# Software-pipelined step order for the fused embedding lookup, pair-interaction and MLP kernel: transposes of the next tile and the MLP of the previous tile spread between eight gram parts, with renumbered transpose-bank uses, simpler progress semaphores and a longer one-hot ring

A Trainium2 kernel in raw Bass, reviewed for correctness before it was run.

## The reference

~~~python
import numpy as np
import jax
import jax.numpy as jnp
def _softmax(x, axis=-1):
    return jax.nn.softmax(x, axis=axis)
def _gelu(x):
    return jax.nn.gelu(x, approximate=True)
def _silu(x):
    return jax.nn.silu(x)
def _sigmoid(x):
    return jax.nn.sigmoid(x)
def _layernorm(x, axis=-1, eps=1e-05):
    m = jnp.mean(x, axis=axis, keepdims=True)
    v = jnp.var(x, axis=axis, keepdims=True)
    return (x - m) / jnp.sqrt(v + eps)
def _scatter_add(tgt, idx, src, axis=0):
    return tgt.at[idx].add(src)
def _segment_sum(src, seg, n):
    return jax.ops.segment_sum(src, seg, n)
kernel_name = 'mk_dlrm_tower_d1_rec_r8_dbd913'
def setup_inputs(seed: int=0):
    np.random.seed(seed)
    _w = jnp.asarray
    def _rec_inputs():
        import jax
        import jax.numpy as jnp
        _tk = jax.random.key(seed)
        ids = jnp.stack([jax.random.randint(jax.random.fold_in(_tk, 200 + f), (2048,), 0, v, jnp.int32) for f, v in enumerate([12500, 1250, 12500, 125000, 12500, 12500, 1000, 12500, 1000, 1250, 12500, 1000, 1000, 1000, 1000, 1250, 1250, 1250, 1250, 1250, 1250, 1000, 1000, 1250, 1000, 1000])], axis=1)
        tbl_0 = 0.05 * jax.random.normal(jax.random.fold_in(_tk, 500 + 0), (12500, 128), jnp.float32)
        tbl_1 = 0.05 * jax.random.normal(jax.random.fold_in(_tk, 500 + 1), (1250, 128), jnp.float32)
        tbl_2 = 0.05 * jax.random.normal(jax.random.fold_in(_tk, 500 + 2), (12500, 128), jnp.float32)
        tbl_3 = 0.05 * jax.random.normal(jax.random.fold_in(_tk, 500 + 3), (125000, 128), jnp.float32)
        tbl_4 = 0.05 * jax.random.normal(jax.random.fold_in(_tk, 500 + 4), (12500, 128), jnp.float32)
        tbl_5 = 0.05 * jax.random.normal(jax.random.fold_in(_tk, 500 + 5), (12500, 128), jnp.float32)
        tbl_6 = 0.05 * jax.random.normal(jax.random.fold_in(_tk, 500 + 6), (1000, 128), jnp.float32)
        tbl_7 = 0.05 * jax.random.normal(jax.random.fold_in(_tk, 500 + 7), (12500, 128), jnp.float32)
        tbl_8 = 0.05 * jax.random.normal(jax.random.fold_in(_tk, 500 + 8), (1000, 128), jnp.float32)
        tbl_9 = 0.05 * jax.random.normal(jax.random.fold_in(_tk, 500 + 9), (1250, 128), jnp.float32)
        tbl_10 = 0.05 * jax.random.normal(jax.random.fold_in(_tk, 500 + 10), (12500, 128), jnp.float32)
        tbl_11 = 0.05 * jax.random.normal(jax.random.fold_in(_tk, 500 + 11), (1000, 128), jnp.float32)
        tbl_12 = 0.05 * jax.random.normal(jax.random.fold_in(_tk, 500 + 12), (1000, 128), jnp.float32)
        tbl_13 = 0.05 * jax.random.normal(jax.random.fold_in(_tk, 500 + 13), (1000, 128), jnp.float32)
        tbl_14 = 0.05 * jax.random.normal(jax.random.fold_in(_tk, 500 + 14), (1000, 128), jnp.float32)
        tbl_15 = 0.05 * jax.random.normal(jax.random.fold_in(_tk, 500 + 15), (1250, 128), jnp.float32)
        tbl_16 = 0.05 * jax.random.normal(jax.random.fold_in(_tk, 500 + 16), (1250, 128), jnp.float32)
        tbl_17 = 0.05 * jax.random.normal(jax.random.fold_in(_tk, 500 + 17), (1250, 128), jnp.float32)
        tbl_18 = 0.05 * jax.random.normal(jax.random.fold_in(_tk, 500 + 18), (1250, 128), jnp.float32)
        tbl_19 = 0.05 * jax.random.normal(jax.random.fold_in(_tk, 500 + 19), (1250, 128), jnp.float32)
        tbl_20 = 0.05 * jax.random.normal(jax.random.fold_in(_tk, 500 + 20), (1250, 128), jnp.float32)
        tbl_21 = 0.05 * jax.random.normal(jax.random.fold_in(_tk, 500 + 21), (1000, 128), jnp.float32)
        tbl_22 = 0.05 * jax.random.normal(jax.random.fold_in(_tk, 500 + 22), (1000, 128), jnp.float32)
        tbl_23 = 0.05 * jax.random.normal(jax.random.fold_in(_tk, 500 + 23), (1250, 128), jnp.float32)
        tbl_24 = 0.05 * jax.random.normal(jax.random.fold_in(_tk, 500 + 24), (1000, 128), jnp.float32)
        tbl_25 = 0.05 * jax.random.normal(jax.random.fold_in(_tk, 500 + 25), (1000, 128), jnp.float32)
        _rk = jax.random.fold_in(_tk, 7)
        r_dense_x = -0.000514642 + 1.00011 * jax.random.normal(jax.random.fold_in(_rk, 101), (2048, 128), jnp.float32)
        W_top1 = 0.0456912 * jax.random.normal(jax.random.fold_in(_tk, 801), (479, 512), jnp.float32)
        W_top2 = 0.0441942 * jax.random.normal(jax.random.fold_in(_tk, 802), (512, 256), jnp.float32)
        W_top3 = 0.0625 * jax.random.normal(jax.random.fold_in(_tk, 803), (256, 1), jnp.float32)
        b_top1 = jnp.zeros((512,), jnp.float32)
        b_top2 = jnp.zeros((256,), jnp.float32)
        return (r_dense_x, ids, tbl_0, tbl_1, tbl_2, tbl_3, tbl_4, tbl_5, tbl_6, tbl_7, tbl_8, tbl_9, tbl_10, tbl_11, tbl_12, tbl_13, tbl_14, tbl_15, tbl_16, tbl_17, tbl_18, tbl_19, tbl_20, tbl_21, tbl_22, tbl_23, tbl_24, tbl_25, W_top1, b_top1, W_top2, b_top2, W_top3)
    r_dense_x, ids, tbl_0, tbl_1, tbl_2, tbl_3, tbl_4, tbl_5, tbl_6, tbl_7, tbl_8, tbl_9, tbl_10, tbl_11, tbl_12, tbl_13, tbl_14, tbl_15, tbl_16, tbl_17, tbl_18, tbl_19, tbl_20, tbl_21, tbl_22, tbl_23, tbl_24, tbl_25, W_top1, b_top1, W_top2, b_top2, W_top3 = _rec_inputs()
    def _L0_rec_setup():
        import jax, jax.numpy as jnp
        import numpy as np
        F = 26
        D = 128
        B = 2048
        _TRIU_I, _TRIU_J = np.triu_indices(F + 1, k=1)
        _TRIU_I = jnp.asarray(_TRIU_I)
        _TRIU_J = jnp.asarray(_TRIU_J)
        key = jax.random.key(seed)
        k1, k2 = jax.random.split(key)
        sparse_x = jax.random.normal(k1, (B, F, D), dtype=jnp.float32)
        dense_x = jax.random.normal(k2, (B, D), dtype=jnp.float32)
        return {'sparse_x': sparse_x, 'dense_x': dense_x}
    _L0_rec_all = _L0_rec_setup()
    _L0_rec_in = {k: v for k, v in _L0_rec_all.items() if k in ()}
    del _L0_rec_all
    return {'r_dense_x': r_dense_x, 'ids': ids, 'tbl_0': tbl_0, 'tbl_1': tbl_1, 'tbl_2': tbl_2, 'tbl_3': tbl_3, 'tbl_4': tbl_4, 'tbl_5': tbl_5, 'tbl_6': tbl_6, 'tbl_7': tbl_7, 'tbl_8': tbl_8, 'tbl_9': tbl_9, 'tbl_10': tbl_10, 'tbl_11': tbl_11, 'tbl_12': tbl_12, 'tbl_13': tbl_13, 'tbl_14': tbl_14, 'tbl_15': tbl_15, 'tbl_16': tbl_16, 'tbl_17': tbl_17, 'tbl_18': tbl_18, 'tbl_19': tbl_19, 'tbl_20': tbl_20, 'tbl_21': tbl_21, 'tbl_22': tbl_22, 'tbl_23': tbl_23, 'tbl_24': tbl_24, 'tbl_25': tbl_25, 'W_top1': W_top1, 'b_top1': b_top1, 'W_top2': W_top2, 'b_top2': b_top2, 'W_top3': W_top3}
def reference(r_dense_x, ids, tbl_0, tbl_1, tbl_2, tbl_3, tbl_4, tbl_5, tbl_6, tbl_7, tbl_8, tbl_9, tbl_10, tbl_11, tbl_12, tbl_13, tbl_14, tbl_15, tbl_16, tbl_17, tbl_18, tbl_19, tbl_20, tbl_21, tbl_22, tbl_23, tbl_24, tbl_25, W_top1, b_top1, W_top2, b_top2, W_top3):
    import jax
    import jax.numpy as jnp
    def _L0_rec_ref(sparse_x, dense_x):
        import jax, jax.numpy as jnp
        import numpy as np
        F = 26
        D = 128
        B = 2048
        _TRIU_I, _TRIU_J = np.triu_indices(F + 1, k=1)
        _TRIU_I = jnp.asarray(_TRIU_I)
        _TRIU_J = jnp.asarray(_TRIU_J)
        combined = jnp.concatenate([sparse_x, dense_x[:, None, :]], axis=1)
        interact = jnp.einsum('bfd,bgd->bfg', combined, combined)
        return interact[:, _TRIU_I, _TRIU_J]
    e = jnp.stack([tbl_0[ids[:, 0]], tbl_1[ids[:, 1]], tbl_2[ids[:, 2]], tbl_3[ids[:, 3]], tbl_4[ids[:, 4]], tbl_5[ids[:, 5]], tbl_6[ids[:, 6]], tbl_7[ids[:, 7]], tbl_8[ids[:, 8]], tbl_9[ids[:, 9]], tbl_10[ids[:, 10]], tbl_11[ids[:, 11]], tbl_12[ids[:, 12]], tbl_13[ids[:, 13]], tbl_14[ids[:, 14]], tbl_15[ids[:, 15]], tbl_16[ids[:, 16]], tbl_17[ids[:, 17]], tbl_18[ids[:, 18]], tbl_19[ids[:, 19]], tbl_20[ids[:, 20]], tbl_21[ids[:, 21]], tbl_22[ids[:, 22]], tbl_23[ids[:, 23]], tbl_24[ids[:, 24]], tbl_25[ids[:, 25]]], axis=1)
    z = _L0_rec_ref(e, r_dense_x)
    z = z.reshape(z.shape[0], -1)
    h = jnp.concatenate([z, r_dense_x], axis=1)
    h = jnp.maximum(h @ W_top1 + b_top1, 0.0)
    h = jnp.maximum(h @ W_top2 + b_top2, 0.0)
    y = h @ W_top3
    return y
_drawn_inputs = setup_inputs
def setup_inputs(seed=0):
    import zlib
    import numpy as np
    out = dict(_drawn_inputs(seed))
    spreads = {'b_top1': (0.0, 0.1), 'b_top2': (0.0, 0.1)}
    factors = {}
    for name, (base, spread) in spreads.items():
        noise = np.random.default_rng([zlib.crc32(name.encode()), seed]).standard_normal(out[name].shape)
        drawn = base * np.exp(spread * noise) if base else spread * noise
        out[name] = jnp.asarray(drawn.astype(out[name].dtype))
    for name, factor in factors.items():
        out[name] = (out[name] * factor).astype(out[name].dtype)
    return out
~~~

## The kernel before

This version passed the check below.

~~~python
from contextlib import ExitStack
import numpy as np
import concourse.bass as bass
from concourse import mybir
from concourse.alu_op_type import AluOpType as ALU
ACT = mybir.ActivationFunctionType
F32 = mybir.dt.float32
F32R = mybir.dt.float32r
I32 = mybir.dt.int32
P = 128
B = 2048
D = 128
F = 26
TILES = B // P
CT = 2
CHUNKS = TILES // CT
CS = CT * P
Q = 32
QUADS = P // Q
ONE_HOT = [6, 8, 11, 12, 13, 14, 21, 22]
GATHERED = [f for f in range(F) if f not in ONE_HOT]
NO, NG = len(ONE_HOT), len(GATHERED)
ROWS = 1000
KT = 8
RP = ROWS // KT
DENSE = 26
ORDER = GATHERED + [DENSE] + ONE_HOT
NF = F + 1
NROW = NG + 1
GROUP = 4
GROUPS = [list(range(g, min(g + GROUP, NROW))) for g in range(0, NROW, GROUP)]
NGR = len(GROUPS)
GS = NF - 1
PK = (NF - 1) // 2
PAIRS = PK * NF
ZT = [(s, min(P, PAIRS - s)) for s in range(0, PAIRS, P)]
H1, H2 = 512, 256
T1, T2 = H1 // P, H2 // P
OH_RING = 8
UNITS = NO * KT
TR_USES = NO + CT * NGR
Z_AT = 3
assert UNITS % OH_RING == 0 and PAIRS == NF * (NF - 1) // 2
def build(nc, t_, out):
    ctx = ExitStack()
    with ctx:
        def sb(name, shape, dt=F32):
            return ctx.enter_context(nc.sbuf_tensor(name, shape, dt))
        def pb(name, shape):
            return ctx.enter_context(nc.psum_tensor(name, shape, F32))
        def sem(name):
            return ctx.enter_context(nc.semaphore(name))
        gather_ids = [sb(f"gather_ids{t}", [P, F], I32) for t in range(CT)]
        rows = [sb(f"rows{t}", [P, NROW, D]) for t in range(CT)]
        xt = [sb(f"xt{t}", [P, P, NF]) for t in range(CT)]
        dense_t = [sb(f"dense_t{t}", [P, P]) for t in range(CT)]
        onehot_ids = sb("onehot_ids", [P, NO, CS], I32)
        ids_f = sb("ids_f", [P, NO, CS])
        onehot = sb("onehot", [P, OH_RING, CS], F32R)
        raw = [sb(f"raw{i}", [P, KT, D]) for i in range(2)]
        table = sb("table", [P, NO, 2, KT, D], F32R)
        row_no_i = sb("row_no_i", [P, KT], I32)
        row_no = sb("row_no", [P, KT])
        ident = sb("ident", [P, P])
        lower = sb("lower", [P, PK, PK])
        zs = sb("zs", [P, GS, Q])
        packed = sb("packed", [P, PK, NF])
        zt = sb("zt", [P, len(ZT), P])
        h1 = sb("h1", [P, T1, P])
        h2 = sb("h2", [P, T2, P])
        w1 = sb("w1", [P, len(ZT) + 1, H1])
        w2 = sb("w2", [P, T1, H2])
        cols = sb("cols", [P, T1 + T2 + T2])
        y = sb("y", [P, TILES])
        ps_tr = [pb(f"ps_tr{i}", [P, 512]) for i in range(2)]
        ps_gram = [pb(f"ps_gram{t}", [P, Q, Q]) for t in range(CT)]
        ps_zt = pb("ps_zt", [P, 512])
        ps_mlp = pb("ps_mlp", [P, 512])
        ps_y = ps_zt[:, len(ZT) * P:len(ZT) * P + 1]
        s_gids = [sem(f"s_gids{t}") for t in range(CT)]
        s_oids = sem("s_oids")
        s_ids_f = sem("s_ids_f")
        s_dense = [sem(f"s_dense{t}") for t in range(CT)]
        s_rows = [[sem(f"s_rows{t}_{g}") for g in range(NGR)] for t in range(CT)]
        s_raw = [sem(f"s_raw{i}") for i in range(2)]
        s_w = sem("s_w")
        s_cols = sem("s_cols")
        s_out = sem("s_out")
        s_ident = sem("s_ident")
        s_const = sem("s_const")
        s_rowno = sem("s_rowno")
        s_high = sem("s_high")
        s_low = sem("s_low")
        s_unit = sem("s_unit")
        s_unit_used = sem("s_unit_used")
        s_tr = sem("s_tr")
        s_evac = sem("s_evac")
        s_turned = sem("s_turned")
        s_gram = sem("s_gram")
        s_zero = sem("s_zero")
        s_zs = sem("s_zs")
        s_pack1 = sem("s_pack1")
        s_packed = sem("s_packed")
        s_ztps = sem("s_ztps")
        s_zt = sem("s_zt")
        s_h1ps = sem("s_h1ps")
        s_h1 = sem("s_h1")
        s_h2ps = sem("s_h2ps")
        s_h2 = sem("s_h2")
        s_yps = sem("s_yps")
        s_y = sem("s_y")
        s_carrier = {e: sem(f"s_carrier_{e}") for e in ("dve", "pool", "sp")}
        dense_v = t_["r_dense_x"].rearrange("(p t) d -> p t d", t=TILES)
        ids_v = t_["ids"].rearrange("(p t) f -> p t f", t=TILES)
        def loop(eng, first, body, last):
            first(0)
            with eng.Fori(1, CHUNKS - 1) as c:
                body(c)
            last(CHUNKS - 1)
        block = ctx.enter_context(nc.Block())
        @block.sync
        def _(sp):
            def load_gather_ids(c, t):
                sp.dma_start(gather_ids[t][:, :], ids_v[:, bass.ds(c * CT + t, 1), :].rearrange("p o f -> p (o f)")
                             ).then_inc(s_gids[t], 16)
            def load_dense(c, t):
                sp.dma_start(rows[t][:, NG, :], dense_v[:, bass.ds(c * CT + t, 1), :].rearrange("p o d -> p (o d)")
                             ).then_inc(s_dense[t], 16)
            def load_onehot_ids(c):
                sp.dma_start(onehot_ids[:, :, :].rearrange("p a s -> p (a s)"),
                             t_["ids_onehot"][bass.ds(c, 1), :].to_broadcast([P, NO * CS])).then_inc(s_oids, 16)
            def ahead(c):
                for t in range(CT):
                    for g in range(NGR):
                        n = len([r for r in GROUPS[g] if r < NG])
                        if n:
                            sp.wait_ge(s_rows[t][g], (c + 1) * (16 * n))
                            sp.sem_inc(s_carrier["sp"], 1)
                    load_gather_ids(c + 1, t)
                    if t == 0:
                        sp.wait_ge(s_ids_f, c + 1)
                        sp.sem_inc(s_carrier["sp"], 1)
                        load_onehot_ids(c + 1)
                    sp.wait_ge(s_turned, c * CT + (t + 1))
                    sp.sem_inc(s_carrier["sp"], 1)
                    load_dense(c + 1, t)
            for t in range(CT):
                load_gather_ids(0, t)
            load_onehot_ids(0)
            sp.dma_start(cols[:, :], t_["cols"]).then_inc(s_cols, 16)
            for j, f in enumerate(ONE_HOT):
                if j >= 2:
                    sp.wait_ge(s_low, j - 1)
                sp.dma_start(raw[j % 2][0:RP, :, :], t_[f"tbl_{f}"].rearrange("(p k) d -> p k d", k=KT)
                             ).then_inc(s_raw[j % 2], 16)
            for t in range(CT):
                load_dense(0, t)
            full = sum(n == P for _, n in ZT)
            sp.dma_start(w1[:, 0:full, :], t_["w1"][0:full * P, :].rearrange("(k p) n -> p k n", p=P)).then_inc(s_w, 16)
            sp.dma_start(w1[0:ZT[-1][1], full, :], t_["w1"][full * P:PAIRS, :]).then_inc(s_w, 16)
            sp.dma_start(w1[:, len(ZT), :], t_["w1"][PAIRS:PAIRS + D, :]).then_inc(s_w, 16)
            sp.dma_start(w2[:, :, :], t_["W_top2"].rearrange("(k p) n -> p k n", p=P)).then_inc(s_w, 16)
            ahead(0)
            with sp.Fori(1, CHUNKS - 1) as c:
                ahead(c)
            sp.wait_ge(s_y, TILES)
            sp.dma_start(out.rearrange("(p t) o -> p (t o)", t=TILES), y[:, :]).then_inc(s_out, 16)
            sp.wait_ge(s_out, 16)
        @block.gpsimd
        def _(pool):
            def gather(c):
                for t in range(CT):
                    pool.wait_ge(s_gids[t], (c + 1) * 16)
                    if not isinstance(c, int) or c > 0:
                        pool.wait_ge(s_turned, (c - 1) * CT + (t + 1))
                    pool.sem_inc(s_carrier["pool"], 1)
                    for r, f in enumerate(GATHERED):
                        pool.indirect_dma_start(
                            rows[t][:, r, :], None, t_[f"tbl_{f}"],
                            bass.IndirectOffsetOnAxis(ap=gather_ids[t][:, f:f + 1], axis=0)
                        ).then_inc(s_rows[t][r // GROUP], 16)
            pool.iota(row_no_i[:, :], pattern=[[1, KT]], base=0, channel_multiplier=KT).then_inc(s_const, 1)
            pool.memset(ident[:, :], 0.0).then_inc(s_ident, 1)
            pool.memset(lower[:, :, :], 1.0).then_inc(s_const, 1)
            pool.wait_ge(s_ident, 1)
            pool.affine_select(out=ident[:, :], in_=ident[:, :], compare_op=ALU.not_equal, fill=1.0,
                               base=0, pattern=[[-1, P]], channel_multiplier=1).then_inc(s_ident, 1)
            pool.wait_ge(s_const, 2)
            pool.affine_select(out=lower[:, :, :], in_=lower[:, :, :], compare_op=ALU.is_gt, fill=0.0,
                               base=1, pattern=[[1, PK], [-1, PK]], channel_multiplier=0).then_inc(s_const, 1)
            gather(0)
            with pool.Fori(1, CHUNKS) as c:
                gather(c)
        @block.vector
        def _(dve):
            def make_units(c, lo, hi):
                for u in range(lo, hi):
                    j, k = divmod(u, KT)
                    if not isinstance(c, int) or c > 0:
                        dve.wait_ge(s_unit_used, (c - 1) * UNITS + (UNITS + u - OH_RING + 1))
                    elif u >= OH_RING:
                        dve.wait_ge(s_unit_used, u - OH_RING + 1)
                    nc.vector.tensor_scalar(onehot[0:RP, u % OH_RING, :], ids_f[0:RP, j, :],
                                            row_no[0:RP, k:k + 1], None, ALU.is_equal).then_inc(s_unit, 1)
            def units_start(c):
                dve.wait_ge(s_ids_f, c + 1)
                make_units(c, 0, OH_RING)
            def pack(c, t):
                dve.wait_ge(s_gram, c * CT + (t + 1))
                nc.vector.transpose(zs[:, :, :], ps_gram[t][:, :, 0:GS].rearrange("p s g -> p g s")).then_inc(s_zs, 1)
                dve.wait_ge(s_zs, c * CT + (t + 1))
                if t > 0 or not isinstance(c, int) or c > 0:
                    dve.wait_ge(s_ztps, c * CT + t)
                nc.vector.tensor_copy(packed[:, :, :], zs[:, GS - 1:GS - 1 - PK:-1, NF - 1::-1][:, :, 0:NF]
                                      ).then_inc(s_pack1, 1)
                dve.wait_ge(s_pack1, c * CT + (t + 1))
                dve.sem_inc(s_carrier["dve"], 1)
                nc.vector.copy_predicated(packed[:, :, 0:PK], lower[:, :, :].bitcast(I32), zs[:, 0:PK, 0:PK]
                                          ).then_inc(s_packed, 1)
            for t in range(CT):
                nc.vector.memset(ps_gram[t][:, :, :], 0.0).then_inc(s_zero, 1)
            dve.wait_ge(s_const, 1)
            nc.vector.tensor_copy(row_no[:, :], row_no_i[:, :]).then_inc(s_rowno, 1)
            for j in range(NO):
                dve.wait_ge(s_high, j + 1)
                nc.vector.tensor_tensor(table[0:RP, j, 1, :, :], raw[j % 2][0:RP, :, :],
                                        table[0:RP, j, 0, :, :].bitcast(F32), ALU.subtract).then_inc(s_low, 1)
                if j == 0:
                    dve.wait_ge(s_rowno, 1)
                    units_start(0)
            make_units(0, OH_RING, UNITS)
            dve.wait_ge(s_const, 3)
            pack(0, 0)
            units_start(1)
            def chunk(c):
                pack(c - 1, CT - 1)
                make_units(c, OH_RING, UNITS)
                for t in range(CT - 1):
                    pack(c, t)
            with dve.Fori(1, CHUNKS - 1) as c:
                chunk(c)
                units_start(c + 1)
            chunk(CHUNKS - 1)
            pack(CHUNKS - 1, CT - 1)
        @block.scalar
        def _(act):
            def evac_onehot(c):
                for j in range(NO):
                    act.wait_ge(s_tr, c * TR_USES + (j + 1))
                    if j == 0 and (not isinstance(c, int) or c > 0):
                        act.wait_ge(s_gram, c * CT)
                    for t in range(CT):
                        i = nc.scalar.copy(xt[t][:, :, NROW + j], ps_tr[j % 2][:, t * P:(t + 1) * P])
                    i.then_inc(s_evac, 1)
            def convert_ids(c):
                act.wait_ge(s_oids, (c + 1) * 16)
                if not isinstance(c, int) or c > 0:
                    act.wait_ge(s_unit, c * UNITS)
                nc.scalar.copy(ids_f[0:RP, :, :], onehot_ids[0:RP, :, :]).then_inc(s_ids_f, 1)
            def evac_rows(c, t, lo, hi):
                for g in range(lo, hi):
                    use = NO + t * NGR + g
                    act.wait_ge(s_tr, c * TR_USES + (use + 1))
                    n, a = len(GROUPS[g]), GROUPS[g][0]
                    if NG in GROUPS[g]:
                        k = GROUPS[g].index(NG)
                        nc.scalar.copy(dense_t[t][:, :], ps_tr[use % 2][:, k * P:(k + 1) * P])
                    nc.scalar.copy(xt[t][:, :, a:a + n].rearrange("p s f -> p f s"),
                                   ps_tr[use % 2][:, 0:n * P].rearrange("p (f s) -> p f s", f=n)).then_inc(s_evac, 1)
            def evac_zt(c, t):
                act.wait_ge(s_ztps, c * CT + (t + 1))
                full = sum(n == P for _, n in ZT)
                nc.scalar.copy(zt[:, 0:full, :].rearrange("p k s -> p (k s)"), ps_zt[:, 0:full * P])
                nc.scalar.copy(zt[0:ZT[-1][1], full, :], ps_zt[0:ZT[-1][1], full * P:(full + 1) * P]).then_inc(s_zt, 1)
            def mlp(c, t):
                act.wait_ge(s_h1ps, c * CT + (t + 1))
                for j in range(T1):
                    i = nc.scalar.activation(h1[:, j, :], ps_mlp[:, j * P:(j + 1) * P], ACT.Relu,
                                         bias=cols[:, j:j + 1])
                i.then_inc(s_h1, 1)
                act.wait_ge(s_h2ps, c * CT + (t + 1))
                for j in range(T2):
                    i = nc.scalar.activation(h2[:, j, :], ps_mlp[:, j * P:(j + 1) * P], ACT.Relu,
                                         bias=cols[:, T1 + j:T1 + j + 1])
                i.then_inc(s_h2, 1)
                act.wait_ge(s_yps, c * CT + (t + 1))
                nc.scalar.copy(y[:, bass.ds(c * CT + t, 1)], ps_y).then_inc(s_y, 1)
            def step(c, t, before):
                evac_rows(c, t, 0, Z_AT)
                if before:
                    evac_zt(*before)
                evac_rows(c, t, Z_AT, NGR)
                if before:
                    mlp(*before)
            convert_ids(0)
            for j in range(NO):
                act.wait_ge(s_raw[j % 2], 16 * (j // 2 + 1))
                nc.scalar.copy(table[0:RP, j, 0, :, :], raw[j % 2][0:RP, :, :]).then_inc(s_high, 1)
            act.wait_ge(s_cols, 16)
            evac_onehot(0)
            step(0, 0, None)
            convert_ids(1)
            step(0, 1, (0, 0))
            with act.Fori(1, CHUNKS - 1) as c:
                evac_onehot(c)
                step(c, 0, (c - 1, CT - 1))
                convert_ids(c + 1)
                step(c, 1, (c, 0))
            evac_onehot(CHUNKS - 1)
            step(CHUNKS - 1, 0, (CHUNKS - 2, CT - 1))
            step(CHUNKS - 1, 1, (CHUNKS - 1, 0))
            evac_zt(CHUNKS - 1, CT - 1)
            mlp(CHUNKS - 1, CT - 1)
        @block.tensor
        def _(pe):
            def bank_free(c, use):
                if not isinstance(c, int) or c > 0:
                    pe.wait_ge(s_evac, (c - 1) * TR_USES + (TR_USES + use - 1))
                elif use >= 2:
                    pe.wait_ge(s_evac, use - 1)
            def lookup(c):
                for j in range(NO):
                    bank_free(c, j)
                    for k in range(KT):
                        pe.wait_ge(s_unit, c * UNITS + (j * KT + k + 1))
                        if isinstance(c, int) and c == 0 and k == 0:
                            pe.wait_ge(s_low, j + 1)
                        for part in range(2):
                            i = nc.tensor.matmul(ps_tr[j % 2][:, 0:CS], table[0:RP, j, part, k, :],
                                                 onehot[0:RP, (j * KT + k) % OH_RING, :],
                                                 start=(k == 0 and part == 0), stop=(k == KT - 1 and part == 1))
                        i.then_inc(s_unit_used, 1)
                    pe.wait_ge(s_unit_used, c * UNITS + (j + 1) * KT)
                    pe.sem_inc(s_tr, 1)
            def turn(c, t, lo, hi):
                for g in range(lo, hi):
                    use = NO + t * NGR + g
                    bank_free(c, use)
                    n = len([r for r in GROUPS[g] if r < NG])
                    if n:
                        pe.wait_ge(s_rows[t][g], (c + 1) * (16 * n))
                    if NG in GROUPS[g]:
                        pe.wait_ge(s_dense[t], (c + 1) * 16)
                    for k, r in enumerate(GROUPS[g]):
                        i = nc.tensor.transpose(ps_tr[use % 2][:, k * P:(k + 1) * P], rows[t][:, r, :], ident[:, :])
                    i.then_inc(s_tr, 1)
                    if g == NGR - 1:
                        pe.wait_ge(s_tr, c * TR_USES + (use + 1))
                        pe.sem_inc(s_turned, 1)
            def gram(c, t, lo, hi):
                if lo == 0:
                    pe.wait_ge(s_evac, c * TR_USES + (NO + (t + 1) * NGR))
                    if not isinstance(c, int) or c > 0:
                        pe.wait_ge(s_zs, (c - 1) * CT + (t + 1))
                    else:
                        pe.wait_ge(s_zero, CT)
                for s in range(lo, hi):
                    for q in range(QUADS):
                        i = nc.tensor.matmul(ps_gram[t][q * Q:q * Q + GS, s, 0:GS], xt[t][:, q * Q + s, 0:GS],
                                             xt[t][:, q * Q + s, 1:NF], start=True, stop=True)
                if hi == Q:
                    i.then_inc(s_gram, 1)
            def turn_pairs(c, t):
                pe.wait_ge(s_packed, c * CT + (t + 1))
                if t > 0 or not isinstance(c, int) or c > 0:
                    pe.wait_ge(s_y, c * CT + t)
                flat = packed[:, :, :].rearrange("p k i -> p (k i)")
                for k, (a, n) in enumerate(ZT):
                    i = nc.tensor.transpose(ps_zt[0:n, k * P:(k + 1) * P], flat[:, a:a + n], ident[:, :])
                i.then_inc(s_ztps, 1)
            def layer1(c, t):
                pe.wait_ge(s_zt, c * CT + (t + 1))
                if t > 0 or not isinstance(c, int) or c > 0:
                    pe.wait_ge(s_h2, c * CT + t)
                else:
                    pe.wait_ge(s_w, 16 * 4)
                for j in range(T1):
                    for k in range(len(ZT) + 1):
                        n = ZT[k][1] if k < len(ZT) else D
                        x = zt[0:n, k, :] if k < len(ZT) else dense_t[t][:, :]
                        i = nc.tensor.matmul(ps_mlp[:, j * P:(j + 1) * P], w1[0:n, k, j * P:(j + 1) * P], x,
                                             start=(k == 0), stop=(k == len(ZT)))
                i.then_inc(s_h1ps, 1)
            def layer2(c, t):
                pe.wait_ge(s_h1, c * CT + (t + 1))
                for j in range(T2):
                    for k in range(T1):
                        i = nc.tensor.matmul(ps_mlp[:, j * P:(j + 1) * P], w2[:, k, j * P:(j + 1) * P], h1[:, k, :],
                                             start=(k == 0), stop=(k == T1 - 1))
                i.then_inc(s_h2ps, 1)
            def layer3(c, t):
                pe.wait_ge(s_h2, c * CT + (t + 1))
                for k in range(T2):
                    i = nc.tensor.matmul(ps_y, h2[:, k, :], cols[:, T1 + T2 + k:T1 + T2 + k + 1],
                                         start=(k == 0), stop=(k == T2 - 1))
                i.then_inc(s_yps, 1)
            def step(c, t, before):
                turn(c, t, 0, Z_AT)
                if before:
                    turn_pairs(*before)
                turn(c, t, Z_AT, NGR)
                if before:
                    layer1(*before)
                gram(c, t, 0, Q // 4)
                if before:
                    layer2(*before)
                gram(c, t, Q // 4, Q // 2)
                if before:
                    layer3(*before)
                gram(c, t, Q // 2, Q)
            pe.wait_ge(s_ident, 2)
            pe.wait_ge(s_cols, 16)
            lookup(0)
            step(0, 0, None)
            step(0, 1, (0, 0))
            with pe.Fori(1, CHUNKS) as c:
                lookup(c)
                step(c, 0, (c - 1, CT - 1))
                step(c, 1, (c, 0))
            turn_pairs(CHUNKS - 1, CT - 1)
            layer1(CHUNKS - 1, CT - 1)
            layer2(CHUNKS - 1, CT - 1)
            layer3(CHUNKS - 1, CT - 1)
def pair_row(a, b):
    f, g = min(a, b), max(a, b)
    return f * NF - f * (f + 1) // 2 + (g - f - 1)
def kernel(**inputs):
    import concourse.bacc as bacc
    from concourse.bass_utils import run_bass_kernel_spmd
    nc = bacc.Bacc("TRN2", target_bir_lowering=False, num_devices=1)
    x = {name: np.ascontiguousarray(a) for name, a in inputs.items()}
    slots = [(i, k) if i < k else (NF - 1 - i, NF - k) for k in range(1, PK + 1) for i in range(NF)]
    perm = [pair_row(ORDER[f], ORDER[g]) for f, g in slots] + list(range(PAIRS, PAIRS + D))
    arrays = {name: x[name] for name in ["r_dense_x", "ids", "W_top2"] + [f"tbl_{f}" for f in range(F)]}
    arrays["w1"] = x["W_top1"][perm]
    arrays["cols"] = np.ascontiguousarray(np.concatenate(
        [x["b_top1"].reshape(T1, P), x["b_top2"].reshape(T2, P), x["W_top3"].reshape(T2, P)]).T)
    ids = x["ids"].reshape(P, CHUNKS, CT, F)[:, :, :, ONE_HOT]
    arrays["ids_onehot"] = np.ascontiguousarray(ids.transpose(1, 3, 2, 0)).reshape(CHUNKS, NO * CS)
    t_ = {n: nc.dram_tensor(f"in_{n}", a.shape, mybir.dt.from_np(a.dtype), kind="ExternalInput").ap()
          for n, a in arrays.items()}
    out = nc.dram_tensor("out_y", (B, 1), F32, kind="ExternalOutput").ap()
    build(nc, t_, out)
    r = run_bass_kernel_spmd(nc, [{f"in_{n}": a for n, a in arrays.items()}], core_ids=[0])
    return r.results[0]["out_y"]
~~~

## The change

The step is cut into eight gram parts, and a shared table `ORDER_OF_STEP` places the previous tile's MLP stages and the next tile's transposes between them, so TensorE has independent work while ScalarE evacuates. Uses of the two transpose banks are renumbered by `use_of_table` and `use_of_group` to follow the new issue order. `s_tr` now counts transposed groups only, lookup completion is read straight from `s_unit_used`, and `s_turned` goes away. The one-hot ring doubles to 16 so VectorE can run further ahead.

~~~diff
--- before.py
+++ after.py
@@ -35,12 +35,12 @@
 PAIRS = PK * NF
 ZT = [(s, min(P, PAIRS - s)) for s in range(0, PAIRS, P)]
 H1, H2 = 512, 256
 T1, T2 = H1 // P, H2 // P
-OH_RING = 8
+OH_RING = 16
 UNITS = NO * KT
 TR_USES = NO + CT * NGR
-Z_AT = 3
+PARTS = 8
 assert UNITS % OH_RING == 0 and PAIRS == NF * (NF - 1) // 2
 def build(nc, t_, out):
     ctx = ExitStack()
     with ctx:
@@ -94,9 +94,8 @@
         s_unit = sem("s_unit")
         s_unit_used = sem("s_unit_used")
         s_tr = sem("s_tr")
         s_evac = sem("s_evac")
-        s_turned = sem("s_turned")
         s_gram = sem("s_gram")
         s_zero = sem("s_zero")
         s_zs = sem("s_zs")
         s_pack1 = sem("s_pack1")
@@ -111,13 +110,26 @@
         s_y = sem("s_y")
         s_carrier = {e: sem(f"s_carrier_{e}") for e in ("dve", "pool", "sp")}
         dense_v = t_["r_dense_x"].rearrange("(p t) d -> p t d", t=TILES)
         ids_v = t_["ids"].rearrange("(p t) f -> p t f", t=TILES)
-        def loop(eng, first, body, last):
-            first(0)
-            with eng.Fori(1, CHUNKS - 1) as c:
-                body(c)
-            last(CHUNKS - 1)
+        def use_of_table(c, j):
+            return j if isinstance(c, int) and c == 0 else (c * TR_USES) + (NGR + j)
+        def use_of_group(c, t, g):
+            return NO + g if t == 0 else (c * TR_USES) + (NO + t * NGR + g)
+        def table_bank(c, j):
+            return ps_tr[use_of_table(0 if isinstance(c, int) and c == 0 else 2, j) % 2]
+        def group_bank(t, g):
+            return ps_tr[use_of_group(0, t, g) % 2]
+        ORDER_OF_STEP = [[], [], ["Z"], ["1", "T0"], ["2", "T1"], ["3", "T2"], ["T3"]]
+        ORDER_OF_STEP.append([f"T{g}" for g in range(4, NGR)])
+        def between(t, mlp, turn):
+            return [w for part in ORDER_OF_STEP for w in part if (turn if w[0] == "T" else mlp)]
+        def tile_of(c, t, what):
+            if what[0] == "T":
+                return c, t + 1, int(what[1:])
+            return (c, t - 1) if t > 0 else (c - 1, CT - 1)
+        def row_copies(c, t, g):
+            return ((c + t // CT) + 1) * (16 * len([r for r in GROUPS[g] if r < NG]))
         block = ctx.enter_context(nc.Block())
         @block.sync
         def _(sp):
             def load_gather_ids(c, t):
@@ -140,9 +152,9 @@
                     if t == 0:
                         sp.wait_ge(s_ids_f, c + 1)
                         sp.sem_inc(s_carrier["sp"], 1)
                         load_onehot_ids(c + 1)
-                    sp.wait_ge(s_turned, c * CT + (t + 1))
+                    sp.wait_ge(s_tr, (c * CT + (t + 1)) * NGR)
                     sp.sem_inc(s_carrier["sp"], 1)
                     load_dense(c + 1, t)
             for t in range(CT):
                 load_gather_ids(0, t)
@@ -171,9 +183,9 @@
             def gather(c):
                 for t in range(CT):
                     pool.wait_ge(s_gids[t], (c + 1) * 16)
                     if not isinstance(c, int) or c > 0:
-                        pool.wait_ge(s_turned, (c - 1) * CT + (t + 1))
+                        pool.wait_ge(s_tr, ((c - 1) * CT + (t + 1)) * NGR)
                     pool.sem_inc(s_carrier["pool"], 1)
                     for r, f in enumerate(GATHERED):
                         pool.indirect_dma_start(
                             rows[t][:, r, :], None, t_[f"tbl_{f}"],
@@ -245,112 +257,106 @@
         @block.scalar
         def _(act):
             def evac_onehot(c):
                 for j in range(NO):
-                    act.wait_ge(s_tr, c * TR_USES + (j + 1))
+                    act.wait_ge(s_unit_used, c * UNITS + (j + 1) * KT)
                     if j == 0 and (not isinstance(c, int) or c > 0):
                         act.wait_ge(s_gram, c * CT)
                     for t in range(CT):
-                        i = nc.scalar.copy(xt[t][:, :, NROW + j], ps_tr[j % 2][:, t * P:(t + 1) * P])
+                        i = nc.scalar.copy(xt[t][:, :, NROW + j], table_bank(c, j)[:, t * P:(t + 1) * P])
                     i.then_inc(s_evac, 1)
             def convert_ids(c):
                 act.wait_ge(s_oids, (c + 1) * 16)
                 if not isinstance(c, int) or c > 0:
                     act.wait_ge(s_unit, c * UNITS)
                 nc.scalar.copy(ids_f[0:RP, :, :], onehot_ids[0:RP, :, :]).then_inc(s_ids_f, 1)
-            def evac_rows(c, t, lo, hi):
-                for g in range(lo, hi):
-                    use = NO + t * NGR + g
-                    act.wait_ge(s_tr, c * TR_USES + (use + 1))
-                    n, a = len(GROUPS[g]), GROUPS[g][0]
-                    if NG in GROUPS[g]:
-                        k = GROUPS[g].index(NG)
-                        nc.scalar.copy(dense_t[t][:, :], ps_tr[use % 2][:, k * P:(k + 1) * P])
-                    nc.scalar.copy(xt[t][:, :, a:a + n].rearrange("p s f -> p f s"),
-                                   ps_tr[use % 2][:, 0:n * P].rearrange("p (f s) -> p f s", f=n)).then_inc(s_evac, 1)
+            def evac_group(c, t, g):
+                act.wait_ge(s_tr, (c * CT + t) * NGR + (g + 1))
+                if g == 0 and (t >= CT or not isinstance(c, int) or c > 0):
+                    act.wait_ge(s_gram, c * CT + (t - CT + 1))
+                n, a = len(GROUPS[g]), GROUPS[g][0]
+                bank, x = group_bank(t, g), xt[t % CT]
+                if NG in GROUPS[g]:
+                    k = GROUPS[g].index(NG)
+                    nc.scalar.copy(dense_t[t % CT][:, :], bank[:, k * P:(k + 1) * P])
+                nc.scalar.copy(x[:, :, a:a + n].rearrange("p s f -> p f s"),
+                               bank[:, 0:n * P].rearrange("p (f s) -> p f s", f=n)).then_inc(s_evac, 1)
             def evac_zt(c, t):
                 act.wait_ge(s_ztps, c * CT + (t + 1))
                 full = sum(n == P for _, n in ZT)
                 nc.scalar.copy(zt[:, 0:full, :].rearrange("p k s -> p (k s)"), ps_zt[:, 0:full * P])
                 nc.scalar.copy(zt[0:ZT[-1][1], full, :], ps_zt[0:ZT[-1][1], full * P:(full + 1) * P]).then_inc(s_zt, 1)
-            def mlp(c, t):
+            def relu1(c, t):
                 act.wait_ge(s_h1ps, c * CT + (t + 1))
                 for j in range(T1):
                     i = nc.scalar.activation(h1[:, j, :], ps_mlp[:, j * P:(j + 1) * P], ACT.Relu,
-                                         bias=cols[:, j:j + 1])
+                                             bias=cols[:, j:j + 1])
                 i.then_inc(s_h1, 1)
+            def relu2(c, t):
                 act.wait_ge(s_h2ps, c * CT + (t + 1))
                 for j in range(T2):
                     i = nc.scalar.activation(h2[:, j, :], ps_mlp[:, j * P:(j + 1) * P], ACT.Relu,
-                                         bias=cols[:, T1 + j:T1 + j + 1])
+                                             bias=cols[:, T1 + j:T1 + j + 1])
                 i.then_inc(s_h2, 1)
+            def keep_y(c, t):
                 act.wait_ge(s_yps, c * CT + (t + 1))
                 nc.scalar.copy(y[:, bass.ds(c * CT + t, 1)], ps_y).then_inc(s_y, 1)
-            def step(c, t, before):
-                evac_rows(c, t, 0, Z_AT)
-                if before:
-                    evac_zt(*before)
-                evac_rows(c, t, Z_AT, NGR)
-                if before:
-                    mlp(*before)
+            work = {"Z": evac_zt, "1": relu1, "2": relu2, "3": keep_y, "T": evac_group}
+            def step(c, t, mlp=True, turn=True):
+                for what in between(t, mlp, turn):
+                    work[what[0]](*tile_of(c, t, what))
             convert_ids(0)
             for j in range(NO):
                 act.wait_ge(s_raw[j % 2], 16 * (j // 2 + 1))
                 nc.scalar.copy(table[0:RP, j, 0, :, :], raw[j % 2][0:RP, :, :]).then_inc(s_high, 1)
             act.wait_ge(s_cols, 16)
             evac_onehot(0)
-            step(0, 0, None)
+            for g in range(NGR):
+                evac_group(0, 0, g)
+            step(0, 0, mlp=False)
             convert_ids(1)
-            step(0, 1, (0, 0))
+            step(0, 1)
             with act.Fori(1, CHUNKS - 1) as c:
                 evac_onehot(c)
-                step(c, 0, (c - 1, CT - 1))
+                step(c, 0)
                 convert_ids(c + 1)
-                step(c, 1, (c, 0))
+                step(c, 1)
             evac_onehot(CHUNKS - 1)
-            step(CHUNKS - 1, 0, (CHUNKS - 2, CT - 1))
-            step(CHUNKS - 1, 1, (CHUNKS - 1, 0))
+            step(CHUNKS - 1, 0)
+            step(CHUNKS - 1, 1, turn=False)
             evac_zt(CHUNKS - 1, CT - 1)
-            mlp(CHUNKS - 1, CT - 1)
+            relu1(CHUNKS - 1, CT - 1)
+            relu2(CHUNKS - 1, CT - 1)
+            keep_y(CHUNKS - 1, CT - 1)
         @block.tensor
         def _(pe):
-            def bank_free(c, use):
-                if not isinstance(c, int) or c > 0:
-                    pe.wait_ge(s_evac, (c - 1) * TR_USES + (TR_USES + use - 1))
-                elif use >= 2:
+            def bank_free(use):
+                if not isinstance(use, int) or use >= 2:
                     pe.wait_ge(s_evac, use - 1)
             def lookup(c):
                 for j in range(NO):
-                    bank_free(c, j)
+                    bank_free(use_of_table(c, j))
                     for k in range(KT):
                         pe.wait_ge(s_unit, c * UNITS + (j * KT + k + 1))
                         if isinstance(c, int) and c == 0 and k == 0:
                             pe.wait_ge(s_low, j + 1)
                         for part in range(2):
-                            i = nc.tensor.matmul(ps_tr[j % 2][:, 0:CS], table[0:RP, j, part, k, :],
+                            i = nc.tensor.matmul(table_bank(c, j)[:, 0:CS], table[0:RP, j, part, k, :],
                                                  onehot[0:RP, (j * KT + k) % OH_RING, :],
                                                  start=(k == 0 and part == 0), stop=(k == KT - 1 and part == 1))
                         i.then_inc(s_unit_used, 1)
-                    pe.wait_ge(s_unit_used, c * UNITS + (j + 1) * KT)
-                    pe.sem_inc(s_tr, 1)
-            def turn(c, t, lo, hi):
-                for g in range(lo, hi):
-                    use = NO + t * NGR + g
-                    bank_free(c, use)
-                    n = len([r for r in GROUPS[g] if r < NG])
-                    if n:
-                        pe.wait_ge(s_rows[t][g], (c + 1) * (16 * n))
-                    if NG in GROUPS[g]:
-                        pe.wait_ge(s_dense[t], (c + 1) * 16)
-                    for k, r in enumerate(GROUPS[g]):
-                        i = nc.tensor.transpose(ps_tr[use % 2][:, k * P:(k + 1) * P], rows[t][:, r, :], ident[:, :])
-                    i.then_inc(s_tr, 1)
-                    if g == NGR - 1:
-                        pe.wait_ge(s_tr, c * TR_USES + (use + 1))
-                        pe.sem_inc(s_turned, 1)
+            def turn(c, t, g):
+                bank_free(use_of_group(c, t, g))
+                if any(r < NG for r in GROUPS[g]):
+                    pe.wait_ge(s_rows[t % CT][g], row_copies(c, t, g))
+                if NG in GROUPS[g]:
+                    pe.wait_ge(s_dense[t % CT], ((c + t // CT) + 1) * 16)
+                for k, r in enumerate(GROUPS[g]):
+                    i = nc.tensor.transpose(group_bank(t, g)[:, k * P:(k + 1) * P], rows[t % CT][:, r, :], ident[:, :])
+                i.then_inc(s_tr, 1)
             def gram(c, t, lo, hi):
                 if lo == 0:
-                    pe.wait_ge(s_evac, c * TR_USES + (NO + (t + 1) * NGR))
+                    pe.wait_ge(s_evac, use_of_group(c, t + 1, 0))
                     if not isinstance(c, int) or c > 0:
                         pe.wait_ge(s_zs, (c - 1) * CT + (t + 1))
                     else:
                         pe.wait_ge(s_zero, CT)
@@ -393,31 +399,29 @@
                 for k in range(T2):
                     i = nc.tensor.matmul(ps_y, h2[:, k, :], cols[:, T1 + T2 + k:T1 + T2 + k + 1],
                                          start=(k == 0), stop=(k == T2 - 1))
                 i.then_inc(s_yps, 1)
-            def step(c, t, before):
-                turn(c, t, 0, Z_AT)
-                if before:
-                    turn_pairs(*before)
-                turn(c, t, Z_AT, NGR)
-                if before:
-                    layer1(*before)
-                gram(c, t, 0, Q // 4)
-                if before:
-                    layer2(*before)
-                gram(c, t, Q // 4, Q // 2)
-                if before:
-                    layer3(*before)
-                gram(c, t, Q // 2, Q)
+            work = {"Z": turn_pairs, "1": layer1, "2": layer2, "3": layer3, "T": turn}
+            def step(c, t, mlp=True, turn=True):
+                for part, whats in enumerate(ORDER_OF_STEP):
+                    gram(c, t, part * (Q // PARTS), (part + 1) * (Q // PARTS))
+                    for what in whats:
+                        if turn if what[0] == "T" else mlp:
+                            work[what[0]](*tile_of(c, t, what))
             pe.wait_ge(s_ident, 2)
             pe.wait_ge(s_cols, 16)
             lookup(0)
-            step(0, 0, None)
-            step(0, 1, (0, 0))
-            with pe.Fori(1, CHUNKS) as c:
+            for g in range(NGR):
+                turn(0, 0, g)
+            step(0, 0, mlp=False)
+            step(0, 1)
+            with pe.Fori(1, CHUNKS - 1) as c:
                 lookup(c)
-                step(c, 0, (c - 1, CT - 1))
-                step(c, 1, (c, 0))
+                step(c, 0)
+                step(c, 1)
+            lookup(CHUNKS - 1)
+            step(CHUNKS - 1, 0)
+            step(CHUNKS - 1, 1, turn=False)
             turn_pairs(CHUNKS - 1, CT - 1)
             layer1(CHUNKS - 1, CT - 1)
             layer2(CHUNKS - 1, CT - 1)
             layer3(CHUNKS - 1, CT - 1)
~~~

## The check

The check is the build for the chip, then a run in the instruction-level simulator with its race detector on. The run must end, and the outputs must be finite and agree with the reference within bounds. The ways it can end:

A. it passes
B. a data race: two accesses to the same memory (SBUF, PSUM or DRAM) that nothing orders, a PSUM bank conflict among them
C. a semaphore race: a wait that different increments can meet, or an increment or clear that is not ordered with a wait and can change what the wait sees
D. deadlock or hang: instructions wait on each other for ever, whether the build finds the cycle, the simulator stops, or the run times out
E. NaN or inf turns up in an output or on the way
F. wrong values: finite, but they differ from the reference by more than the check allows
G. a read of memory that was never written or still holds another tile's data, or an access out of bounds
H. the build refuses the kernel: no space, an operand or instruction that the hardware rules do not allow, or a check of the builder such as low-precision accumulation
I. the chip stops the program with an error

## The review, before the run

Constants: NO=8, NG=18, NGR=5 (the dense row is in group 4), TR_USES=18, UNITS=64, CT=2, CHUNKS=8, PARTS=8. `ORDER_OF_STEP` has seven literal lists plus `["T4"]`, so eight parts of four values of `s`. `lo == 0` and `hi == Q` each fire once per tile.

**Transpose banks (highest risk).**
- TensorE issues lookup(0) as uses 0–7, tile (0,0) as 8–12, tile (0,1) as 13–17 and tile (1,0) as 18–22.
- For c≥1, `use_of_table` gives 18c+5..18c+12. Groups with t=1 give 18c+13..17, and groups with t=2 give 18c+18..22.
- The sequence is gapless up to 143. ScalarE evacuates in the same order, because both sides read one table.
- `pe.wait_ge(s_evac, use - 1)` means use−2, the previous user of that bank, has been read.
- TR_USES is even, so parity does not depend on c. `table_bank` uses j%2 for chunk 0 and (41+j)%2 otherwise, which matches 18c+5+j.

**`s_tr`.** Only transposes increment it, five per tile, in TensorE order.
- ScalarE waits `(c * CT + t) * NGR + (g + 1)`, which is correct for t=2 as tile (c+1,0).
- SP and Pool wait for five times the number of turned tiles before overwriting `rows[t]`. The last transpose of a group carries the increment, so all reads of that buffer are done.

**`s_unit_used`.** `c * UNITS + (j + 1) * KT` is reached by the last matmul of table j.

**`xt`.**
- `evac_group` at g=0 waits `s_gram` ≥ 2c+1 for t=2, so gram(c,0) has finished with `xt[0]`. For t=1 it waits ≥ 2c, so gram(c−1,1) has finished with `xt[1]`.
- `evac_onehot` writes both tiles after `s_gram` ≥ 2c.
- Gram waits `s_evac` ≥ 18c+13 or 18c+18, which covers every column of its tile. For chunk 0 these are 13 and 18.

**`dense_t` (least trusted).** T4 of step t overwrites the buffer that layer1 of tile t−1 reads in the same step. On ScalarE, "1" precedes T4, and `relu1` waits `s_h1ps`, which the last layer1 matmul raises. The overwrite is therefore ordered. The new tile's read follows its own gram, which waited on `s_evac`.

**Rows and dense arrival.** Tile (c+1,0) is turned in step(c,1) with `((c + t // CT) + 1)`, giving c+2 rounds. That matches loads 0..c+1. The next gather into the buffer needs `s_tr` past that tile, so no early increment can meet the wait.

**One-hot ring.** 64 % 16 = 0. Unit u of chunk c waits for use 64c+u−15. The first 16 units of chunk 0 need no wait. `ids_f` is rewritten only after `s_unit` ≥ 64(c+1).

**Deadlock walk.**
- In a step, TensorE runs Z, 1, T0, 2, T1, 3, T2, T3, T4, and ScalarE does the same. T2 needs T0 evacuated; ScalarE does that before relu2, which layer3 already required.
- step(c,1) needs dense (c+1,0), which SP loads after `s_tr` ≥ (2c+1)·5. That count was reached in step(c−1,1), or in the prologue for c=0.
- pack(c−1,1) needs turn_pairs(c−1,0) and all grams of chunk c−1. Both precede lookup(c).
- `convert_ids(c+1)` needs all units of chunk c, and VectorE makes them before pack(c,0). `units_start(c+1)` comes after pack(c,0), so turn_pairs(c,0) is not blocked.
- The loops of TensorE, ScalarE, VectorE and SP cover chunks 1–6. Chunk 7 is peeled on TensorE and ScalarE alike, with `turn=False` on the last step and an MLP tail.

**Other PSUM.** turn_pairs waits `s_y`, layer1 waits the previous `s_h2`, layer2 waits `s_h1`, and gram waits `s_zs`. Each accumulation group is issued whole, so no interleaved start clears another group. The eight banks are unchanged.

**Space and Python.** The ring adds 8 KiB per partition, for about 174 KiB in all, under the roughly 208 KiB usable that the Trainium skill's page "SBUF — State Buffer" states. The parameter `turn` in `step` shadows the function, but `work` captured it earlier. No reference to `s_turned` or `Z_AT` remains. Nested expressions such as `(c * CT + t) * NGR + ...` extend forms already used in the loops.

**Numerics.** The arithmetic and the column permutation are unchanged.

Chances: A 91%, B 3%, C 1%, D 2%, E 0.5%, F 1%, G 0.5%, H 1%, I 0%.

Forecast: A.

## The result

The version passed the check.

## Why

The pass rests on four orderings that the change had to rebuild. Each can be counted from the code.

**Transpose banks.** TensorE issues eight table uses, then five group uses for tile (0,0), then five for tile (0,1). These are uses 0–7, 8–12 and 13–17. Tile (1,0) takes 18–22 at the end of chunk 0, so `lookup(1)` starts at 23, which is what `(c * TR_USES) + (NGR + j)` gives for c=1. The last group, in chunk 7, is use 143, and ScalarE raises `s_evac` 144 times. `bank_free` waits for `use - 1`, which means use−2, the previous holder of that bank, has been read. Chunk 0 alone has tables at even start 0, and later chunks start at an odd use. `table_bank` passes 0 or 2 to cover that difference. Had it kept the old `ps_tr[j % 2]`, while the waits followed the new numbers, a table of chunk 1 would have gone into the bank of the use just before it, which the wait does not cover.

**`xt` written a tile early.** Groups of the next tile are now evacuated while the current tile's gram runs. For t=2 the code waits for `c * CT + (t - CT + 1)` = 2c+1, so gram (c,0) has finished reading `xt[0]`. The wait in `evac_onehot`, `c * CT`, only covers the grams of earlier chunks. Without the added wait in `evac_group`, no `s_gram` wait on ScalarE would cover gram (c,0) before that write. The order would then still follow from the `s_tr` wait at the head of `evac_group`, raised by a transpose that TensorE issues after gram (c,0), and also from `evac_zt`(c,0) earlier in the same step: its `s_ztps` follows `pack(c, 0)`, which waits for that gram.

**`dense_t` with less slack.** T4 of a step writes the same buffer that layer1 of the previous tile reads in that step, because tiles t−1 and t+1 share parity. `ORDER_OF_STEP` puts "1" before T4. On ScalarE, `relu1` waits `s_h1ps`, raised by the last layer1 matmul, before the copy into `dense_t`. Placing T4 before "1" would let ScalarE overwrite the dense input still to be read by layer1.

**Progress counts.** `s_tr` is now raised only by transposes, five per tile. SP and Pool wait for `(c * CT + (t + 1)) * NGR` and `((c - 1) * CT + (t + 1)) * NGR`, so `rows[t]` is free before it is refilled. Had the increment after each table stayed, these thresholds would have been met too early. `evac_onehot` now waits on `s_unit_used`, which the last matmul of each pair raises.

**Progress of the engines.** TensorE and ScalarE walk the same table, and both peel chunk 7 with `turn=False` on its last step. Turning tile (c+1,0) in the second step of chunk c needs its dense row. SP loads that row once tile (c,0) is turned, which is earlier in TensorE's order.

**Ring.** Unit u waits for 64c+u−15 used units, and 64 % 16 = 0, so slots line up between chunks. The buffers total about 174 KiB per partition.

The evidence is one passing run plus these counts. No run leaves out one of the waits, so which of them the run needed is not shown. Nothing printed shows a time for either version.

## On a chip

A simulator pass does not show that a chip run is clean or faster. The Trainium skill's page "PSUM — Partial Sum Buffer" says that two engines on one bank and quadrant at once raise an error and can corrupt data; by the code, `s_tr`, `s_unit_used` and `s_evac` keep TensorE and ScalarE apart on the transpose banks, but no chip run or timing is shown.

## The review in hindsight

The review forecast A, and A is the result. The deciding step was numbering the bank uses in TensorE's issue order and finding that "The sequence is gapless up to 143", with ScalarE evacuating in that same order. That count, with `TR_USES` even, closes bank reuse, the parity in `table_bank` and the thresholds used by `gram`.

Its point of least trust was a fair one, though nothing failed there. `dense_t` is a buffer whose slack the reorder shortened, and the review closed it through `s_h1ps` and the position of "1" before T4 in `ORDER_OF_STEP`. The deadlock walk went through SP, VectorE and ScalarE rather than stopping at TensorE; Pool's wait was checked under `s_tr`, not in that walk. No real flaw was found in it.

## What to carry to other kernels

When work is moved one tile earlier, list every double-buffered tile it writes and find the last reader again, since the tile two back, which uses the same buffer, may now still have reads to come, as had to be checked for `dense_t` and `xt` here. When uses of a small set of banks are renumbered, write the issue order out with numbers through the first chunk, one loop trip and the last chunk, and check parity and wait value against the same numbering. When a semaphore changes what it counts, recompute every wait on it, on every engine.
